# A change to a kernel

A Trainium2 kernel in raw Bass. Each change is traced through the code before it is run; then its result is given, and at the end why.

## The inputs

From the reference program:

~~~python
kernel_name = 'mk_decoder_postln_d1_seqx_r8_844c80'
~~~

The reference program's inputs, by name, type and shape:

~~~text
x: float32 [4, 256, 256]
ctx_512: float32 [4, 256, 64]
L0_attn_W_Q: float32 [16, 128, 256]
L0_attn_W_K: float32 [16, 128, 256]
L0_attn_W_V: float32 [16, 128, 256]
L0_attn_W_O: float32 [16, 256, 128]
L0_xattn_Wq: float32 [64, 64]
L0_xattn_Wk: float32 [64, 64]
L0_xattn_gamma_raw: float32 []
L0_ffn_gate_weight: float32 [32, 256]
L0_ffn_gate_up_proj: float32 [32, 192, 256]
L0_ffn_down_proj: float32 [32, 256, 96]
L0_ffn_similarity: float32 [32, 32]
~~~

## The kernel

This version passes the check below.

~~~python
from contextlib import ExitStack
import concourse.bass as bass
from concourse import mybir
F32 = mybir.dt.float32
F32R = mybir.dt.float32r
U32 = mybir.dt.uint32
ALU = mybir.AluOpType
ACT = mybir.ActivationFunctionType
AX = mybir.AxisListType
P = 128
BATCH, SEQ, D = 4, 256, 256
TOK = BATCH * SEQ
TILES = TOK // P
KC = D // P
HEADS, DH = 16, 128
PAIRS = HEADS // 2
CTX = 64
TOPK_ADJ = int(SEQ * 0.3)
E, FF = 32, 96
TOP, PRIM = 8, 4
FT = E * FF // P
FG = 3
FSTEPS = FT // FG
BLK = 512
NBLK = TOK // BLK
NEG = -1.0e9
EPS = 1.0e-5
SCALE = float(DH) ** -0.5
ROUNDS = (TOPK_ADJ + 7) // 8
def fills_of_slot(n):
    return {0: [("q", 1)], 1: [("k", 1), ("v", 1)], 2: [("q", 2)], 3: [("k", 2), ("v", 2)],
            4: [("q", 3)], 5: [("v", 3), ("k", 3)], 6: [("q", 0)], 7: [("k", 0), ("v", 0)]}[n]
PER_PAIR = sum(len(fills_of_slot(n)) for n in range(8))
FIRST = [("q", 0), ("k", 0), ("v", 0)]
AT_SLOT = [sum(len(fills_of_slot(m)) for m in range(n)) for n in range(8)]
ORDER = {f: n for n, f in enumerate(FIRST)}
ORDER.update({f: len(FIRST) + AT_SLOT[n] + m
              for n in range(8) for m, f in enumerate(fills_of_slot(n)) if f[1]})
def program(nc, x_tok, x_t, w_qk, w_v, w_o, ctx_t, w_ctx, gamma_raw, gate_t, w_ffn, sim_t, out):
    ctx = ExitStack()
    with ctx:
        def sb(name, shape, dt=F32):
            return ctx.enter_context(nc.sbuf_tensor(name, shape, dt))
        def pair(name, shape):
            return sb(name + "_hi", shape, F32R), sb(name + "_lo", shape, F32R)
        def ps(name, shape):
            return ctx.enter_context(nc.psum_tensor(name, shape, F32))
        def sem(name):
            return ctx.enter_context(nc.semaphore(name))
        ident = sb("ident", [P, P])
        mask = sb("mask", [P, 2 * P])
        iota_e = sb("iota_e", [P, E])
        xs = sb("xs", [P, TILES, D])
        xt_hi, xt_lo = pair("xt", [P, KC, TOK])
        one = sb("one", [P, 1])
        zero = sb("zero", [P, 1])
        adj = sb("adj", [P, TILES * SEQ])
        gam = sb("gam", [P, 4])
        stats = sb("stats", [P, TILES, 6])
        mv = sb("mv", [P, TILES, 2])
        vare, std, rstd = sb("vare", [P, TILES]), sb("std", [P, TILES]), sb("rstd", [P, TILES])
        gate_raw = sb("gate_raw", [P, KC, E])
        gate_hi, gate_lo = pair("gate", [P, KC, E])
        blockdiag = sb("blockdiag", [P, P])
        wf_raw = [sb(f"wf_raw{i}", [P, 6 * P]) for i in range(FG)]
        wf = [pair(f"wf{i}", [P, 6 * P]) for i in range(FG)]
        att = ExitStack()
        def att_sb(name, shape, dt=F32):
            return att.enter_context(nc.sbuf_tensor(name, shape, dt))
        def att_pair(name, shape):
            return att_sb(name + "_hi", shape, F32R), att_sb(name + "_lo", shape, F32R)
        xt_raw = att_sb("xt_raw", [P, KC, TOK])
        raw_a, raw_b = att_sb("raw_a", [P, 2, KC, P]), att_sb("raw_b", [P, 2, KC, P])
        raw_v = att_sb("raw_v", [P, KC, 2 * P])
        raw_o = [att_sb("raw_o0", [P, D]), att_sb("raw_o1", [P, D])]
        wa_hi, wa_lo = att_pair("wa", [P, 2, KC, P])
        wb_hi, wb_lo = att_pair("wb", [P, 2, KC, P])
        wv_hi, wv_lo = att_pair("wv", [P, KC, 2 * P])
        wo = [att_pair("wo0", [P, D]), att_pair("wo1", [P, D])]
        qk = [att_pair("qk0", [P, 2, BLK]), att_pair("qk1", [P, 2, BLK])]
        v_hi, v_lo = att_pair("v", [P, TILES, 2 * DH])
        s_masked_sb = att_sb("s_masked_sb", [P, 3 * P])
        row_max, neg_max = att_sb("row_max", [P, 2]), att_sb("neg_max", [P, 2])
        row_sum, inv_sum = att_sb("row_sum", [P, 2]), att_sb("inv_sum", [P, 2])
        probs, probs_n = att_sb("probs", [P, 3 * P]), [att_sb(f"probs_n{i}", [P, 3 * P]) for i in range(2)]
        pt_hi, pt_lo = att_pair("pt", [P, 3 * P])
        z_hi, z_lo = att_pair("z", [P, 2 * P])
        ctx_sb = att_sb("ctx_sb", [CTX, TOK])
        wctx_sb = att_sb("wctx_sb", [CTX, 2, CTX])
        cq, ck = att_sb("cq", [CTX, TOK]), att_sb("ck", [CTX, TOK])
        sims = att_sb("sims", [P, TILES * SEQ])
        topk_work = [att_sb("topk_work0", [P, SEQ]), att_sb("topk_work1", [P, SEQ])]
        topk_8 = att_sb("topk_8", [P, 8])
        att.close()
        x1 = sb("x1", [P, TILES, D])
        mixed = sb("mixed", [P, TILES, D])
        logits, shifted = sb("logits", [P, TILES, E]), sb("shifted", [P, TILES, E])
        top_v, top_s = sb("top_v", [P, TILES, TOP]), sb("top_s", [P, TILES, TOP])
        top_i, top_if = sb("top_i", [P, TILES, TOP], U32), sb("top_if", [P, TILES, TOP])
        exp_all, exp_top = sb("exp_all", [P, TILES, E]), sb("exp_top", [P, TILES, TOP])
        sum_all, inv_all = sb("sum_all", [P, TILES]), sb("inv_all", [P, TILES])
        sum_top, inv_top = sb("sum_top", [P, TILES]), sb("inv_top", [P, TILES])
        sum_top_c = sb("sum_top_c", [P, TILES])
        prob_top, route_w = sb("prob_top", [P, TILES, TOP]), sb("route_w", [P, TILES, TOP])
        onehot = sb("onehot", [P, TILES, TOP, E])
        onehot_t = sb("onehot_t", [P, TILES, P])
        sec_each = sb("sec_each", [P, TILES, TOP - PRIM, E])
        sec_w = sb("sec_w", [P, TILES, E])
        cand = sb("cand", [P, TILES, PRIM, E])
        best = sb("best", [P, TILES, E])
        moved = [sb(f"moved{i}", [P, TILES, E]) for i in range(PRIM + 1)]
        is_best = sb("is_best", [P, TILES, PRIM, E])
        take = sb("take", [P, TILES, PRIM, E])
        taken, prim_w = sb("taken", [P, TILES, PRIM]), sb("prim_w", [P, TILES, PRIM])
        prim_each = sb("prim_each", [P, TILES, PRIM, E])
        prim_all, kept = sb("prim_all", [P, TILES, E]), sb("kept", [P, TILES, E])
        combine = sb("combine", [P, TILES, E])
        combine_t = sb("combine_t", [E, TOK])
        cw = [sb(f"cw{i}", [P, TOK]) for i in range(FG)]
        silu_g = [sb(f"silu_g{i}", [P, BLK]) for i in range(2)]
        silu_c = [sb(f"silu_c{i}", [P, BLK]) for i in range(2)]
        h_sb = [sb(f"h_sb{i}", [P, BLK]) for i in range(2)]
        h = [pair(f"h{i}", [P, BLK]) for i in range(3)]
        y_sb = sb("y_sb", [P, TILES, D])
        combine_dram = nc.dram_tensor("combine_dram", [E, TOK], F32, kind="Internal").ap()
        acc = [ps(f"acc{b}", [P, 2, D]) for b in range(BATCH)]
        bank_f, bank_s = ps("bank_f", [P, BLK]), ps("bank_s", [P, BLK])
        bank_t, bank_z = ps("bank_t", [P, BLK]), ps("bank_z", [P, BLK])
        sim_banks = [bank_f, bank_s, bank_t, bank_z]
        in_x, in_xt, in_ctx, in_wctx, in_gam = (sem(f"in_{n}") for n in ("x", "xt", "ctx", "wctx", "gam"))
        in_gate, in_sim = sem("in_gate"), sem("in_sim")
        PIECES = "abvop"
        w_in, w_hi_done, w_lo_done = ({k: sem(f"w{k}_{s}") for k in PIECES} for s in ("in", "hi_done", "lo_done"))
        const_made, const_zero = sem("const_made"), sem("const_zero")
        xt_hi_done, xt_lo_done = sem("xt_hi_done"), sem("xt_lo_done")
        ctx_proj, ctx_proj_sb = sem("ctx_proj"), sem("ctx_proj_sb")
        sims_ready, sims_copied, sig_done, adj_scaled = (sem(n) for n in ("sims_ready", "sims_copied", "sig_done", "adj_scaled"))
        gam_sig, gam_done = sem("gam_sig"), sem("gam_done")
        seeded = sem("seeded")
        passed_pool, passed_dve = sem("passed_pool"), sem("passed_dve")
        filled, fill_hi, fill_lo = sem("filled"), sem("fill_hi"), sem("fill_lo")
        scored, masked, neg_done, exp_done = (sem(n) for n in ("scored", "masked", "neg_done", "exp_done"))
        inv_done, norm_done, turned = sem("inv_done"), sem("norm_done"), sem("turned")
        pt_hi_done, pt_lo_done, pv_done = sem("pt_hi_done"), sem("pt_lo_done"), sem("pv_done")
        z_hi_done, z_lo_done, projected = sem("z_hi_done"), sem("z_lo_done"), sem("projected")
        topk_step = sem("topk_step")
        ln_step, std_done, eps_done = sem("ln_step"), sem("std_done"), sem("eps_done")
        adj_sum, x1_done, mixed_done, x2_done = (sem(n) for n in ("adj_sum", "x1_done", "mixed_done", "x2_done"))
        x2_turned, x2t_hi_done, x2t_lo_done = sem("x2_turned"), sem("x2t_hi_done"), sem("x2t_lo_done")
        gate_hi_done, gate_lo_done, logits_done = sem("gate_hi_done"), sem("gate_lo_done"), sem("logits_done")
        route, exps_done, onehot_turned, onehot_sb, cand_done = (sem(n) for n in ("route", "exps_done", "onehot_turned", "onehot_sb", "cand_done"))
        bd_made = sem("bd_made")
        seeded2, combine_turned, combine_sb, combine_out = (sem(n) for n in ("seeded2", "combine_turned", "combine_sb", "combine_out"))
        wf_in, wf_hi_done, wf_lo_done, cw_in = ([sem(f"{n}{i}") for i in range(FG)] for n in ("wf_in", "wf_hi", "wf_lo", "cw_in"))
        gu_done, silu_done, silu_c_done, h_done, h_hi_done, h_lo_done, down_done = (
            sem(n) for n in ("gu_done", "silu_done", "silu_c_done", "h_done", "h_hi_done", "h_lo_done", "down_done"))
        y_done, y_out = sem("y_done"), [sem(f"y_out{b}") for b in range(BATCH)]
        def wait(eng, semaphore, value):
            if not isinstance(value, int) or value > 0:
                eng.wait_ge(semaphore, value)
        def settle(eng):
            eng.sem_inc(passed_pool if eng is nc.gpsimd else passed_dve, 1)
        raw_of = {"a": raw_a[:].rearrange("p s c e -> p (s c e)"), "b": raw_b[:].rearrange("p s c e -> p (s c e)"),
                  "v": raw_v[:].rearrange("p c e -> p (c e)"), "o": raw_o[0][:], "p": raw_o[1][:]}
        hi_of = {"a": wa_hi[:].rearrange("p s c e -> p (s c e)"), "b": wb_hi[:].rearrange("p s c e -> p (s c e)"),
                 "v": wv_hi[:].rearrange("p c e -> p (c e)"), "o": wo[0][0][:], "p": wo[1][0][:]}
        lo_of = {"a": wa_lo[:].rearrange("p s c e -> p (s c e)"), "b": wb_lo[:].rearrange("p s c e -> p (s c e)"),
                 "v": wv_lo[:].rearrange("p c e -> p (c e)"), "o": wo[0][1][:], "p": wo[1][1][:]}
        def piece_dram(k, q):
            if k == "v":
                return w_v[bass.ds(q, 1)].rearrange("o p n -> p (o n)")
            src, head = (w_qk if k in "ab" else w_o), 2 * q + (k in "bp")
            return src[bass.ds(head, 1)].rearrange("o p n -> p (o n)")
        SPLIT_SLOT = {3: ("a", 1), 5: ("v", 1), 4: ("p", 0), 7: ("b", 1), 0: ("o", 0)}
        LAG_PV, LAG_OUT = 2, 3
        def item_loop(eng, slot):
            for k in range(LAG_OUT):
                slot(k, k, 0, lambda lag, k=k: k >= lag, True)
            with eng.Fori(0, PAIRS - 1) as q:
                for k in range(LAG_OUT, LAG_OUT + 8):
                    slot(q * 8 + k, k % 8, q + k // 8, lambda lag: True, True)
            for k in range(LAG_OUT, LAG_OUT + 8):
                slot(8 * (PAIRS - 1) + k, k % 8, PAIRS - 1, lambda lag, k=k: k - lag < 8, False)
        def fills_in(n, q, live, more):
            fills = [f for f in fills_of_slot(n) if live(0) and (more or f[1])]
            return fills, PER_PAIR * q + len(FIRST) + AT_SLOT[n]
        def fill_views(what, f):
            if what == "v":
                return v_hi[:, 2 * f:2 * f + 2, :], v_lo[:, 2 * f:2 * f + 2, :]
            hi, lo = qk[f % 2]
            s = "qk".index(what)
            return hi[:, s, :], lo[:, s, :]
        def fill_src(what):
            return bank_f[:] if what != "v" else bank_f[:].rearrange("p (t e) -> p t e", t=2)
        def turn_bank(t):
            return [bank_s, bank_t, bank_z, bank_f][t // 2][:, (t % 2) * 2 * P:(t % 2 + 1) * 2 * P].rearrange("p (c n) -> p c n", c=KC)
        def turned_batch(b):
            return [bank_s, bank_t, bank_z, bank_f][b][:].rearrange("p (t c n) -> p t c n", t=2, c=KC)
        def of_batch(xt, b):
            return xt[:, :, b * SEQ:(b + 1) * SEQ].rearrange("p c (t n) -> p t c n", t=2)
        G, U = [bank_f, bank_t], [bank_s, bank_z]
        def split_at_slot(k, s, K, last, split):
            if k == 4 and not last:
                split(0, s + 1)
            elif k == 0 and not isinstance(K, int):
                split(1, s)
            elif k == 2:
                split(2, s)
        def ffn_loop(eng, slot):
            slot(0, 0, 0, False)
            slot(1, 1, 0, False)
            with eng.Fori(0, FSTEPS - 1) as s:
                for k in range(2, 2 * FG + 2):
                    slot(s * 2 * FG + k, k % (2 * FG), s + k // (2 * FG), False)
            for k in range(2, 2 * FG + 2):
                slot(2 * FG * (FSTEPS - 1) + k, k % (2 * FG), FSTEPS - 1, True)
        block = ctx.enter_context(nc.Block())
        @block.sync
        def _(sp):
            def load_piece(k, q):
                wait(sp, w_lo_done[k], q)
                sp.dma_start(raw_of[k], piece_dram(k, q)).then_inc(w_in[k], 16)
            sp.dma_start(ctx_sb[:], ctx_t).then_inc(in_ctx, 16)
            sp.dma_start(wctx_sb[:], w_ctx).then_inc(in_wctx, 16)
            sp.dma_start(gam[:, 0:1], gamma_raw.to_broadcast([P, 1])).then_inc(in_gam, 16)
            sp.dma_start(xt_raw[:], x_t).then_inc(in_xt, 16)
            load_piece("a", 0)
            load_piece("v", 0)
            sp.dma_start(xs[:], x_tok.rearrange("(t p) d -> p t d", p=P)).then_inc(in_x, 16)
            for k in "bop":
                load_piece(k, 0)
            sp.dma_start(gate_raw[:], gate_t).then_inc(in_gate, 16)
            sp.wait_ge(const_zero, 2)
            for i in range(PRIM):
                sp.dma_start(blockdiag[i * E:(i + 1) * E, i * E:(i + 1) * E], sim_t).then_inc(in_sim, 16)
            for i in range(FG):
                sp.dma_start(wf_raw[i][:], w_ffn[i]).then_inc(wf_in[i], 16)
            with sp.Fori(1, PAIRS) as q:
                for k in "avbop":
                    load_piece(k, q)
            sp.wait_ge(combine_sb, 1)
            sp.dma_start(combine_dram, combine_t[:]).then_inc(combine_out, 16)
            sp.wait_ge(combine_out, 16)
            def load_cw(i, row_of):
                at = 0
                while at < P:
                    expert, inside = divmod(i * P + at, FF)
                    n = min(FF - inside, P - at)
                    src = combine_dram[bass.ds(row_of(expert), 1), :].to_broadcast([n, TOK])
                    sp.dma_start(cw[i][at:at + n, :], src).then_inc(cw_in[i], 16)
                    at += n
            for i in range(FG):
                load_cw(i, lambda expert: expert)
            with sp.Fori(1, FSTEPS) as s:
                for i in range(FG):
                    sp.wait_ge(wf_lo_done[i], s)
                    sp.dma_start(wf_raw[i][:], w_ffn[bass.ds(s * FG + i, 1)].rearrange("o p n -> p (o n)"))\
                        .then_inc(wf_in[i], 16)
                    sp.wait_ge(silu_c_done, s * 2 * FG - 2 * FG + 2 * i + 2)
                    load_cw(i, lambda expert: s * 4 + expert)
            for b in range(BATCH):
                sp.wait_ge(y_done, 2 * b + 2)
                sp.dma_start(out[b * SEQ:(b + 1) * SEQ].rearrange("(t p) d -> p t d", p=P),
                             y_sb[:, 2 * b:2 * b + 2, :]).then_inc(y_out[b], 16)
            for b in range(BATCH):
                sp.wait_ge(y_out[b], 16)
        @block.gpsimd
        def _(pool):
            pool.memset(ident[:], 0.0).then_inc(const_zero, 1)
            pool.memset(blockdiag[:], 0.0).then_inc(const_zero, 1)
            pool.memset(mask[:], 0.0).then_inc(const_zero, 1)
            pool.memset(one[:], 1.0).then_inc(const_zero, 1)
            pool.memset(zero[:], 0.0).then_inc(const_zero, 1)
            pool.wait_ge(const_zero, 5)
            pool.affine_select(out=ident[:], in_=ident[:], compare_op=ALU.not_equal, fill=1.0, base=0,
                               pattern=[[-1, P]], channel_multiplier=1).then_inc(const_made, 1)
            pool.affine_select(out=mask[:, P:], in_=mask[:, P:], compare_op=ALU.is_ge, fill=NEG, base=0,
                               pattern=[[-1, P]], channel_multiplier=1).then_inc(const_made, 1)
            pool.iota(iota_e[:], pattern=[[1, E]], base=0, channel_multiplier=0,
                      allow_small_or_imprecise_dtypes=True).then_inc(const_made, 1)
            def round_to_hi(dst, src):
                return pool.tensor_scalar(dst, src, one[0:src.shape[0], 0:1], zero[0:src.shape[0], 0:1], ALU.mult, ALU.add)
            def split_hi(k, q, free=None):
                pool.wait_ge(w_in[k], (q + 1) * 16)
                if free is not None:
                    pool.wait_ge(*free)
                settle(pool)
                round_to_hi(hi_of[k], raw_of[k]).then_inc(w_hi_done[k], 1)
            for k in "avbo":
                split_hi(k, 0)
            for b in range(BATCH):
                pool.wait_ge(sig_done, b + 1)
                pool.wait_ge(gam_done, 1)
                part = slice(2 * b * SEQ, 2 * (b + 1) * SEQ)
                pool.tensor_scalar(adj[:, part], adj[:, part],
                                   gam[:, 2:3], zero[:, 0:1], ALU.mult, ALU.add).then_inc(adj_scaled, 1)
            pool.wait_ge(in_sim, 16 * PRIM)
            pool.affine_select(out=blockdiag[:], in_=blockdiag[:], compare_op=ALU.not_equal, fill=1.0, base=0,
                               pattern=[[-1, P]], channel_multiplier=1).then_inc(bd_made, 1)
            pool.wait_ge(in_gate, 16)
            round_to_hi(gate_hi[:].rearrange("p c e -> p (c e)"), gate_raw[:].rearrange("p c e -> p (c e)")).then_inc(gate_hi_done, 1)
            def slot(N, n, q, live, more):
                if live(0):
                    dst = probs_n[n % 2]
                    pool.wait_ge(inv_done, N + 1)
                    wait(pool, turned, N - 1)
                    settle(pool)
                    pool.tensor_scalar(dst[:, 0:P], probs[:, 0:P], inv_sum[:, 0:1], zero[:, 0:1],
                                       ALU.mult, ALU.add).then_inc(norm_done, 1)
                    pool.tensor_scalar(dst[:, P:], probs[:, P:], inv_sum[:, 1:2], zero[:, 0:1],
                                       ALU.mult, ALU.add).then_inc(norm_done, 1)
                k, ahead = SPLIT_SLOT.get(n, (None, 0))
                if k and live(0) and (more or not ahead) and not (isinstance(N, int) and N == 0):
                    free = {"a": (filled, PER_PAIR * q + ORDER["k", 1] + 1),
                            "v": (filled, PER_PAIR * q + ORDER["v", 3] + 1),
                            "b": (filled, PER_PAIR * q + ORDER["k", 3] + 1),
                            "o": (projected, q * 8 - 4), "p": (projected, q * 8 + 1)}[k]
                    split_hi(k, q + ahead, free)
                    pool.wait_ge(w_hi_done[k], q + ahead + 1)
                    pool.tensor_tensor(lo_of[k], raw_of[k], hi_of[k].bitcast(F32), ALU.subtract).then_inc(w_lo_done[k], 1)
            item_loop(pool, slot)
            def split_ffn(i, s):
                pool.wait_ge(wf_in[i], (s + 1) * 16)
                settle(pool)
                round_to_hi(wf[i][0][:], wf_raw[i][:]).then_inc(wf_hi_done[i], 1)
            for i in range(FG - 1):
                split_ffn(i, 0)
            def ffn_slot(K, k, s, last):
                if last and k < 2:
                    return
                i, c = k // 2, k % 2
                pool.wait_ge(cw_in[i], s * 32 + 32)
                pool.wait_ge(silu_done, K + 1)
                wait(pool, h_done, K - 1)
                pool.tensor_tensor(silu_c[k % 2][:], silu_g[k % 2][:], cw[i][:, c * BLK:(c + 1) * BLK],
                                   ALU.mult).then_inc(silu_c_done, 1)
                split_at_slot(k, s, K, last, split_ffn)
            ffn_loop(pool, ffn_slot)
        @block.scalar
        def _(act):
            for n, dst in enumerate((cq, cq, ck, ck)):
                if n % 2 == 0:
                    act.wait_ge(ctx_proj, n + 1)
                    act.activation(dst[:, 0:BLK], acc[n][0:CTX].rearrange("p a b -> p (a b)"), ACT.Copy).then_inc(ctx_proj_sb, 1)
            act.wait_ge(in_gam, 16)
            act.activation(gam[:, 1:2], gam[:, 0:1], ACT.Sigmoid).then_inc(gam_sig, 1)
            for b in range(BATCH):
                act.wait_ge(sims_copied, b + 1)
                part = slice(2 * b * SEQ, 2 * (b + 1) * SEQ)
                act.activation(adj[:, part], sims[:, part], ACT.Sigmoid, scale=1.0 / 16).then_inc(sig_done, 1)
            for c in range(NBLK):
                act.wait_ge(in_xt, 16)
                act.activation(xt_hi[:, :, c * BLK:(c + 1) * BLK], xt_raw[:, :, c * BLK:(c + 1) * BLK], ACT.Copy).then_inc(xt_hi_done, 1)
            def fill_copy(what, f, index):
                act.wait_ge(filled, index + 1)
                act.activation(fill_views(what, f)[0], fill_src(what), ACT.Copy).then_inc(fill_hi, 1)
            for index, (what, f) in enumerate(FIRST):
                fill_copy(what, f, index)
            def slot(N, n, q, live, more):
                fills, base = fills_in(n, q, live, more)
                if live(LAG_OUT):
                    act.wait_ge(pv_done, N - LAG_OUT + 1)
                    act.activation(z_hi[:], bank_z[:, 0:2 * P], ACT.Copy).then_inc(z_hi_done, 1)
                if live(LAG_PV):
                    act.wait_ge(turned, N - LAG_PV + 1)
                    act.activation(pt_hi[:], bank_t[:, 0:3 * P], ACT.Copy).then_inc(pt_hi_done, 1)
                if fills:
                    fill_copy(*fills[0], base)
                if live(0):
                    act.wait_ge(neg_done, N + 1)
                    wait(act, norm_done, N * 2)
                    for j, (lo, hi) in enumerate(((0, P), (P, 3 * P))):
                        act.activation(probs[:, lo:hi], s_masked_sb[:, lo:hi], ACT.Exp, bias=neg_max[:, j:j + 1],
                                       scale=SCALE, accum_out=row_sum[:, j:j + 1]).then_inc(exp_done, 1)
                if len(fills) > 1:
                    fill_copy(*fills[1], base + 1)
            item_loop(act, slot)
            act.wait_ge(eps_done, 1)
            act.activation(std[:], vare[:], ACT.Sqrt).then_inc(std_done, 1)
            act.wait_ge(eps_done, 2)
            act.activation(std[:], vare[:], ACT.Sqrt).then_inc(std_done, 1)
            for b in range(BATCH):
                act.wait_ge(x2_turned, 2 * b + 2)
                act.activation(of_batch(xt_hi, b), turned_batch(b), ACT.Copy).then_inc(x2t_hi_done, 1)
            act.wait_ge(route, 3)
            act.activation(exp_all[:], shifted[:], ACT.Exp).then_inc(exps_done, 1)
            act.activation(exp_top[:], top_s[:], ACT.Exp).then_inc(exps_done, 1)
            def ffn_slot(K, k, s, last):
                if not (last and k < 2):
                    act.wait_ge(gu_done, K + 1)
                    wait(act, silu_c_done, K - 1)
                    act.activation(silu_g[k % 2][:], G[k % 2][:], ACT.Silu).then_inc(silu_done, 1)
                if not isinstance(K, int) or K >= 1:
                    if last and k == 1:
                        return
                    act.wait_ge(h_done, K)
                    act.activation(h[(k - 1) % 3][0][:], h_sb[(k - 1) % 2][:], ACT.Copy).then_inc(h_hi_done, 1)
            ffn_loop(act, ffn_slot)
            act.wait_ge(eps_done, 3)
            act.activation(std[:], vare[:], ACT.Sqrt).then_inc(std_done, 1)
        @block.vector
        def _(dve):
            for n, dst in enumerate((cq, cq, ck, ck)):
                if n % 2 == 1:
                    dve.wait_ge(ctx_proj, n + 1)
                    dve.tensor_copy(dst[:, BLK:], acc[n][0:CTX].rearrange("p a b -> p (a b)")).then_inc(ctx_proj_sb, 1)
            dve.wait_ge(gam_sig, 1)
            dve.tensor_scalar(gam[:, 2:3], gam[:, 1:2], 0.5, None, ALU.mult).then_inc(gam_done, 1)
            dve.tensor_scalar(gam[:, 3:4], gam[:, 1:2], -1.0, 2.0, ALU.mult, ALU.add).then_inc(gam_done, 1)
            for b in range(BATCH):
                dve.wait_ge(sims_ready, 2 * b + 2)
                dve.tensor_copy(sims[:, 2 * b * SEQ:2 * (b + 1) * SEQ], sim_banks[b][:]).then_inc(sims_copied, 1)
            def minus_hi(dst, src, hi):
                return dve.tensor_tensor(dst, src, hi.bitcast(F32), ALU.subtract)
            def split_lo(k, q):
                dve.wait_ge(w_hi_done[k], q + 1)
                minus_hi(lo_of[k], raw_of[k], hi_of[k]).then_inc(w_lo_done[k], 1)
            for c in range(NBLK):
                dve.wait_ge(xt_hi_done, c + 1)
                part = slice(c * BLK, (c + 1) * BLK)
                minus_hi(xt_lo[:, :, part], xt_raw[:, :, part], xt_hi[:, :, part]).then_inc(xt_lo_done, 1)
                split_lo("av"[c], 0)
            def fill_rest(what, f, index):
                dve.wait_ge(fill_hi, index + 1)
                hi, lo = fill_views(what, f)
                minus_hi(lo, fill_src(what), hi).then_inc(fill_lo, 1)
            for index, (what, f) in enumerate(FIRST):
                fill_rest(what, f, index)
            split_lo("b", 0)
            split_lo("o", 0)
            dve.wait_ge(gate_hi_done, 1)
            minus_hi(gate_lo[:], gate_raw[:], gate_hi[:]).then_inc(gate_lo_done, 1)
            dve.wait_ge(adj_scaled, BATCH)
            STEPS = 2 * ROUNDS + 1
            def topk(t, j):
                base = t * STEPS if not isinstance(t, int) else t * STEPS
                if j:
                    dve.wait_ge(topk_step, base + j)
                    settle(dve)
                tile = sims[:, bass.ds(t * SEQ, SEQ)]
                if j == 0:
                    ins = dve.tensor_copy(topk_work[0][:], tile)
                elif j == STEPS - 1:
                    last = (TOPK_ADJ - 1) % 8
                    view = adj[:, bass.ds(t * SEQ, SEQ)]
                    ins = dve.scalar_tensor_tensor(out=view, in0=tile, scalar=topk_8[:, last:last + 1], in1=view,
                                                   op0=ALU.is_ge, op1=ALU.mult)
                elif j % 2:
                    ins = dve.max(topk_8[:], topk_work[(j // 2) % 2][:])
                else:
                    ins = dve.match_replace(out=topk_work[(j // 2) % 2][:], in_to_replace=topk_8[:],
                                            in_values=topk_work[(j // 2 + 1) % 2][:], imm_value=-3.0e38)
                ins.then_inc(topk_step, 1)
            TOPK_OF = {3: (0, 3), 4: (3, 6), 5: (6, 9), 6: (9, 12), 7: (12, 15), 0: (15, 17), 1: (17, 19), 2: (19, STEPS)}
            def slot(N, n, q, live, more):
                fills, base = fills_in(n, q, live, more)
                first, end = TOPK_OF[n]
                steps = [(q if n >= LAG_OUT or not more else q - 1, j) for j in range(first, end)] if live(LAG_OUT) else []
                def one_step():
                    if steps:
                        topk(*steps.pop(0))
                if live(LAG_OUT):
                    dve.wait_ge(z_hi_done, N - LAG_OUT + 1)
                    minus_hi(z_lo[:], bank_z[:, 0:2 * P], z_hi[:]).then_inc(z_lo_done, 1)
                one_step()
                if live(LAG_PV):
                    dve.wait_ge(pt_hi_done, N - LAG_PV + 1)
                    minus_hi(pt_lo[:], bank_t[:, 0:3 * P], pt_hi[:]).then_inc(pt_lo_done, 1)
                one_step()
                if len(fills) > 1:
                    fill_rest(*fills[0], base)
                if live(0):
                    dve.wait_ge(scored, N + 1)
                    wait(dve, exp_done, N * 2)
                    settle(dve)
                    dve.tensor_tensor_reduce(out=s_masked_sb[:, 0:P], in0=bank_s[:, 0:P], in1=mask[:, P:], scale=1.0,
                                             scalar=-3.0e38, op0=ALU.add, op1=ALU.max, accum_out=row_max[:, 0:1]).then_inc(masked, 1)
                    dve.tensor_tensor_reduce(out=s_masked_sb[:, P:], in0=bank_s[:, P:3 * P], in1=mask[:], scale=1.0,
                                             scalar=-3.0e38, op0=ALU.add, op1=ALU.max, accum_out=row_max[:, 1:2]).then_inc(masked, 1)
                    dve.wait_ge(masked, N * 2 + 2)
                    dve.tensor_scalar(neg_max[:], row_max[:], -SCALE, None, ALU.mult).then_inc(neg_done, 1)
                one_step()
                if fills:
                    fill_rest(*fills[-1], base + len(fills) - 1)
                if live(0):
                    dve.wait_ge(exp_done, N * 2 + 2)
                    wait(dve, norm_done, N * 2)
                    dve.reciprocal(inv_sum[:], row_sum[:]).then_inc(inv_done, 1)
                while steps:
                    one_step()
            item_loop(dve, slot)
            count = [0]
            def link(ins):
                count[0] += 1
                ins.then_inc(ln_step, 1)
                dve.wait_ge(ln_step, count[0])
            def moments(src):
                for t in range(TILES):
                    ins = dve.bn_stats(stats[:, t, :], src(t))
                link(ins)
                for t in range(TILES):
                    ins = dve.bn_aggr(mv[:, t, :], stats[:, t, :])
                link(ins)
                dve.tensor_scalar(vare[:], mv[:, :, 1], EPS, None, ALU.add).then_inc(eps_done, 1)
            def inverse(n):
                dve.wait_ge(std_done, n)
                link(dve.reciprocal(rstd[:], std[:]))
            dve.wait_ge(projected, BATCH * HEADS)
            moments(lambda t: acc[t // 2][:, t % 2, :])
            inverse(1)
            for t in range(TILES):
                dve.tensor_scalar(x1[:, t, :], acc[t // 2][:, t % 2, :], mv[:, t, 0:1], rstd[:, t:t + 1],
                                  ALU.subtract, ALU.mult).then_inc(x1_done, 1)
            for t in range(TILES):
                dve.wait_ge(x1_done, t + 1)
                dve.wait_ge(adj_sum, 2 * (t // 2) + 2)
                dve.scalar_tensor_tensor(out=mixed[:, t, :], in0=x1[:, t, :], scalar=gam[:, 3:4],
                                         in1=sim_banks[t // 2][:, (t % 2) * SEQ:(t % 2 + 1) * SEQ],
                                         op0=ALU.mult, op1=ALU.add).then_inc(mixed_done, 1)
            dve.wait_ge(mixed_done, TILES)
            moments(lambda t: mixed[:, t, :])
            inverse(2)
            for t in range(TILES):
                dve.tensor_scalar(xs[:, t, :], mixed[:, t, :], mv[:, t, 0:1], rstd[:, t:t + 1],
                                  ALU.subtract, ALU.mult).then_inc(x2_done, 1)
            for b in range(BATCH):
                dve.wait_ge(x2t_hi_done, b + 1)
                minus_hi(of_batch(xt_lo, b), turned_batch(b), of_batch(xt_hi, b)).then_inc(x2t_lo_done, 1)
            dve.wait_ge(logits_done, 1)
            link(dve.tensor_copy(logits[:], bank_f[:, 0:TILES * E].rearrange("p (t e) -> p t e", e=E)))
            for t in range(TILES):
                ins = dve.max(top_v[:, t, :], logits[:, t, :])
            link(ins)
            for t in range(TILES):
                ins = dve.max_index(top_i[:, t, :], top_v[:, t, :], logits[:, t, :])
            ins.then_inc(route, 1)
            first = top_v[:, :, 0:1]
            dve.tensor_tensor(shifted[:], logits[:], first.to_broadcast([P, TILES, E]), ALU.subtract).then_inc(route, 1)
            dve.tensor_tensor(top_s[:], top_v[:], first.to_broadcast([P, TILES, TOP]), ALU.subtract).then_inc(route, 1)
            dve.wait_ge(route, 1)
            link(dve.tensor_copy(top_if[:], top_i[:]))
            iota_b = iota_e[:].rearrange("p (a e) -> p a e", a=1).to_broadcast([P, TILES * TOP, E])
            idx_b = top_if[:].rearrange("p t (k a) -> p (t k) a", a=1).to_broadcast([P, TILES * TOP, E])
            dve.tensor_tensor(onehot[:].rearrange("p t k e -> p (t k) e"), idx_b, iota_b, ALU.is_equal).then_inc(route, 1)
            dve.wait_ge(exps_done, 2)
            link(dve.tensor_reduce(sum_all[:], exp_all[:], AX.X, ALU.add))
            link(dve.reciprocal(inv_all[:], sum_all[:]))
            def col(a, n):
                return a[:].rearrange("p (t o) -> p t o", o=1).to_broadcast([P, TILES, n])
            link(dve.tensor_tensor(prob_top[:], exp_top[:], col(inv_all, TOP), ALU.mult))
            link(dve.tensor_reduce(sum_top[:], prob_top[:], AX.X, ALU.add))
            link(dve.tensor_scalar(sum_top_c[:], sum_top[:], 1.0e-12, None, ALU.max))
            link(dve.reciprocal(inv_top[:], sum_top_c[:]))
            link(dve.tensor_tensor(route_w[:], prob_top[:], col(inv_top, TOP), ALU.mult))
            for t in range(TILES):
                w_b = route_w[:, t, PRIM:].rearrange("p (k a) -> p k a", a=1).to_broadcast([P, TOP - PRIM, E])
                ins = dve.tensor_tensor(sec_each[:, t], onehot[:, t, PRIM:, :], w_b, ALU.mult)
            link(ins)
            link(dve.tensor_reduce(sec_w[:], sec_each[:].rearrange("p t k e -> p t e k"), AX.X, ALU.add))
            dve.wait_ge(onehot_turned, TILES)
            for half in range(2):
                dve.tensor_copy(onehot_t[:, 4 * half:4 * half + 4, :],
                                (bank_s if half == 0 else bank_t)[:].rearrange("p (t n) -> p t n", t=4)).then_inc(onehot_sb, 1)
            for half in range(2):
                dve.wait_ge(cand_done, 4 * half + 4)
                ins = dve.tensor_copy(cand[:, 4 * half:4 * half + 4].rearrange("p t k e -> p (t k e)"), (bank_z if half == 0 else bank_f)[:])
            link(ins)
            link(dve.tensor_reduce(best[:], cand[:].rearrange("p t k e -> p t e k"), AX.X, ALU.max))
            link(dve.scalar_tensor_tensor(out=moved[0][:], in0=best[:], scalar=0.5, in1=sec_w[:], op0=ALU.is_ge, op1=ALU.mult))
            dve.tensor_tensor(kept[:], sec_w[:], moved[0][:], ALU.subtract)
            for i in range(PRIM):
                ins = dve.tensor_tensor(is_best[:, :, i, :], cand[:, :, i, :], best[:], ALU.is_equal)
            link(ins)
            for i in range(PRIM):
                link(dve.tensor_tensor(take[:, :, i, :], is_best[:, :, i, :], moved[i][:], ALU.mult))
                if i < PRIM - 1:
                    link(dve.tensor_tensor(moved[i + 1][:], moved[i][:], take[:, :, i, :], ALU.subtract))
            link(dve.tensor_reduce(taken[:], take[:], AX.X, ALU.add))
            link(dve.tensor_tensor(prim_w[:], taken[:], route_w[:, :, 0:PRIM], ALU.add))
            for t in range(TILES):
                w_b = prim_w[:, t].rearrange("p (k a) -> p k a", a=1).to_broadcast([P, PRIM, E])
                ins = dve.tensor_tensor(prim_each[:, t], onehot[:, t, 0:PRIM, :], w_b, ALU.mult)
            link(ins)
            link(dve.tensor_reduce(prim_all[:], prim_each[:].rearrange("p t k e -> p t e k"), AX.X, ALU.add))
            dve.tensor_tensor(combine[:], prim_all[:], kept[:], ALU.add).then_inc(route, 1)
            dve.wait_ge(combine_turned, TILES)
            dve.tensor_copy(combine_t[:, 0:BLK], bank_s[0:E, :])
            dve.tensor_copy(combine_t[:, BLK:], bank_t[0:E, :]).then_inc(combine_sb, 1)
            def split_ffn(i, s):
                dve.wait_ge(wf_hi_done[i], s + 1)
                minus_hi(wf[i][1][:], wf_raw[i][:], wf[i][0][:]).then_inc(wf_lo_done[i], 1)
            for i in range(FG - 1):
                split_ffn(i, 0)
            def ffn_slot(K, k, s, last):
                if not (last and k < 2):
                    dve.wait_ge(silu_c_done, K + 1)
                    wait(dve, h_lo_done, K - 1)
                    dve.tensor_tensor(h_sb[k % 2][:], U[k % 2][:], silu_c[k % 2][:], ALU.mult).then_inc(h_done, 1)
                if (not isinstance(K, int) or K >= 1) and not (last and k == 1):
                    dve.wait_ge(h_hi_done, K)
                    minus_hi(h[(k - 1) % 3][1][:], h_sb[(k - 1) % 2][:], h[(k - 1) % 3][0][:]).then_inc(h_lo_done, 1)
                split_at_slot(k, s, K, last, split_ffn)
            ffn_loop(dve, ffn_slot)
            dve.wait_ge(down_done, FT * NBLK)
            moments(lambda t: acc[t // 2][:, t % 2, :])
            inverse(3)
            for t in range(TILES):
                dve.tensor_scalar(y_sb[:, t, :], acc[t // 2][:, t % 2, :], mv[:, t, 0:1], rstd[:, t:t + 1],
                                  ALU.subtract, ALU.mult).then_inc(y_done, 1)
        @block.tensor
        def _(pe):
            def three(dst, a, b, start, stop, first_of=True):
                (ah, al), (bh, bl) = a, b
                pe.matmul(dst, ah, bh, start=start, stop=False, skip_group_check=True)
                pe.matmul(dst, ah, bl, start=False, stop=False, skip_group_check=True)
                return pe.matmul(dst, al, bh, start=False, stop=stop, skip_group_check=True)
            pe.wait_ge(in_ctx, 16)
            pe.wait_ge(in_wctx, 16)
            for n in range(4):
                pe.matmul(acc[n][0:CTX].rearrange("p a b -> p (a b)"), wctx_sb[:, n // 2, :],
                          ctx_sb[:, (n % 2) * BLK:(n % 2 + 1) * BLK], start=True, stop=True).then_inc(ctx_proj, 1)
            pe.wait_ge(ctx_proj_sb, 4)
            for t in range(TILES):
                b = t // 2
                pe.matmul(sim_banks[t // 2][:, (t % 2) * SEQ:(t % 2 + 1) * SEQ], cq[:, t * P:(t + 1) * P],
                          ck[:, b * SEQ:(b + 1) * SEQ], start=True, stop=True).then_inc(sims_ready, 1)
            pe.wait_ge(in_x, 16)
            pe.wait_ge(const_made, 3)
            def seed(t):
                return pe.matmul(acc[t // 2][:, t % 2, :], ident[:], xs[:, t, :], start=(t % 2 == 0), stop=(t % 2 == 1),
                                 skip_group_check=True)
            for t in range(TILES):
                ins = seed(t)
            ins.then_inc(seeded, 1)
            def fill(what, f, index):
                wait(pe, fill_lo, index)
                g = f // 2
                if what == "v":
                    for j in range(2):
                        t = 2 * f + j
                        for c in range(KC):
                            tok = slice(t * P, (t + 1) * P)
                            ins = three(bank_f[:, j * 2 * P:(j + 1) * 2 * P], (xt_hi[:, c, tok], xt_lo[:, c, tok]),
                                        (wv_hi[:, c, :], wv_lo[:, c, :]), j == 0 and c == 0, j == 1 and c == KC - 1)
                else:
                    hi, lo = (wa_hi, wa_lo) if g == 0 else (wb_hi, wb_lo)
                    s, part = "qk".index(what), slice((f % 2) * BLK, (f % 2 + 1) * BLK)
                    for c in range(KC):
                        ins = three(bank_f[:], (hi[:, s, c, :], lo[:, s, c, :]), (xt_hi[:, c, part], xt_lo[:, c, part]),
                                    c == 0, c == KC - 1)
                ins.then_inc(filled, 1)
            pe.wait_ge(sims_copied, BATCH)
            pe.wait_ge(xt_lo_done, NBLK)
            pe.wait_ge(w_lo_done["a"], 1)
            pe.wait_ge(w_lo_done["v"], 1)
            for index, (what, f) in enumerate(FIRST):
                fill(what, f, index)
            def need_weights(what, f, q):
                if (what, f) == ("q", 0):
                    pe.wait_ge(w_lo_done["a"], q + 2)
                elif (what, f) == ("v", 0):
                    pe.wait_ge(w_lo_done["v"], q + 2)
                elif (what, f) == ("q", 2):
                    pe.wait_ge(w_lo_done["b"], q + 1)
            def slot(N, n, q, live, more):
                fills, base = fills_in(n, q, live, more)
                if live(LAG_PV):
                    pe.wait_ge(norm_done, (N - LAG_PV) * 2 + 2)
                    wait(pe, pt_lo_done, N - LAG_PV)
                    for j in range(3):
                        ins = pe.transpose(bank_t[:, j * P:(j + 1) * P], probs_n[n % 2][:, j * P:(j + 1) * P], ident[:])
                    ins.then_inc(turned, 1)
                if len(fills) > 1:
                    need_weights(*fills[0], q)
                    fill(*fills[0], base)
                if live(0):
                    g = n // 2
                    pe.wait_ge(fill_lo, PER_PAIR * q + ORDER["k", g] + 1)
                    wait(pe, masked, N * 2)
                    (hi, lo), off = qk[g % 2], (n % 2) * SEQ
                    for j in range(2):
                        tok, keys = slice(off + j * P, off + (j + 1) * P), slice(off, off + (j + 1) * P)
                        ins = three(bank_s[:, (0, P)[j]:(P, 3 * P)[j]], (hi[:, 0, tok], lo[:, 0, tok]),
                                    (hi[:, 1, keys], lo[:, 1, keys]), j == 0, j == 1)
                    ins.then_inc(scored, 1)
                if len(fills) == 1:
                    need_weights(*fills[0], q)
                    fill(*fills[0], base)
                if live(LAG_OUT):
                    m = (n - LAG_OUT) % 8
                    a, b = m // 4, m % 4
                    pe.wait_ge(z_lo_done, N - LAG_OUT + 1)
                    if b == 0:
                        pe.wait_ge(w_lo_done["op"[a]], q + 1)
                    for j in range(2):
                        part = slice(j * P, (j + 1) * P)
                        ins = three(acc[b][:, j, :], (z_hi[:, part], z_lo[:, part]), (wo[a][0][:], wo[a][1][:]), False, False)
                    ins.then_inc(projected, 1)
                if len(fills) > 1:
                    need_weights(*fills[1], q)
                    fill(*fills[1], base + 1)
                if live(LAG_PV):
                    m = (n - LAG_PV) % 8
                    a, b = m // 4, m % 4
                    pe.wait_ge(pt_lo_done, N - LAG_PV + 1)
                    if a == 0:
                        pe.wait_ge(fill_lo, PER_PAIR * q + ORDER["v", b] + 1)
                    wait(pe, z_lo_done, N - LAG_PV)
                    e = slice(a * DH, (a + 1) * DH)
                    three(bank_z[:, 0:2 * P], (v_hi[:, 2 * b, e], v_lo[:, 2 * b, e]), (pt_hi[:, 0:2 * P], pt_lo[:, 0:2 * P]), True, False)
                    three(bank_z[:, P:2 * P], (v_hi[:, 2 * b + 1, e], v_lo[:, 2 * b + 1, e]),
                          (pt_hi[:, 2 * P:], pt_lo[:, 2 * P:]), False, True).then_inc(pv_done, 1)
            item_loop(pe, slot)
            pe.wait_ge(topk_step, TILES * (2 * ROUNDS + 1))
            for t in range(TILES):
                b, r = t // 2, t % 2
                dst = sim_banks[b]
                for c in range(2):
                    part = dst[:, r * SEQ + c * P:r * SEQ + (c + 1) * P]
                    blk = adj[:, (2 * b + c) * SEQ + r * P:(2 * b + c) * SEQ + (r + 1) * P]
                    pe.matmul(part, blk, ident[:], start=(r == 0 and c == 0), stop=False, skip_group_check=True)
                ins = pe.matmul(dst[:, r * SEQ:(r + 1) * SEQ], ident[:], adj[:, t * SEQ:(t + 1) * SEQ], start=False,
                                stop=True, skip_group_check=True)
                ins.then_inc(adj_sum, 1)
            pe.wait_ge(mixed_done, TILES)
            for t in range(TILES):
                pe.wait_ge(x2_done, t + 1)
                for c in range(KC):
                    ins = pe.transpose(turn_bank(t)[:, c, :], xs[:, t, c * P:(c + 1) * P], ident[:])
                ins.then_inc(x2_turned, 1)
            for t in range(TILES):
                ins = seed(t)
            ins.then_inc(seeded2, 1)
            pe.wait_ge(gate_lo_done, 1)
            pe.wait_ge(x2t_lo_done, BATCH)
            for t in range(TILES):
                tok = slice(t * P, (t + 1) * P)
                for c in range(KC):
                    ins = three(bank_f[:, t * E:(t + 1) * E], (xt_hi[:, c, tok], xt_lo[:, c, tok]), (gate_hi[:, c, :], gate_lo[:, c, :]),
                                t == 0 and c == 0, t == TILES - 1 and c == KC - 1)
            ins.then_inc(logits_done, 1)
            pe.wait_ge(route, 4)
            for t in range(TILES):
                dst = (bank_s if t < 4 else bank_t)[:, (t % 4) * P:(t % 4 + 1) * P]
                pe.transpose(dst, onehot[:, t, 0:PRIM, :].rearrange("p k e -> p (k e)"), ident[:]).then_inc(onehot_turned, 1)
            pe.wait_ge(bd_made, 1)
            for t in range(TILES):
                pe.wait_ge(onehot_sb, t // 4 + 1)
                dst = (bank_z if t < 4 else bank_f)[:, (t % 4) * P:(t % 4 + 1) * P]
                pe.matmul(dst, onehot_t[:, t, :], blockdiag[:], start=(t % 4 == 0), stop=(t % 4 == 3),
                          skip_group_check=True).then_inc(cand_done, 1)
            pe.wait_ge(route, 5)
            for t in range(TILES):
                dst = (bank_s if t < 4 else bank_t)[0:E, (t % 4) * P:(t % 4 + 1) * P]
                pe.transpose(dst, combine[:, t, :], ident[:]).then_inc(combine_turned, 1)
            pe.wait_ge(combine_sb, 1)
            def ffn_slot(K, k, s, last):
                i, c = k // 2, k % 2
                if not (last and k < 2):
                    if c == 0:
                        pe.wait_ge(wf_lo_done[i], s + 1)
                    wait(pe, h_done, K - 1)
                    hi, lo = wf[i]
                    part = slice(c * BLK, (c + 1) * BLK)
                    for g, bank in enumerate((G[k % 2], U[k % 2])):
                        for d in range(KC):
                            w = slice((g * KC + d) * P, (g * KC + d + 1) * P)
                            ins = three(bank[:], (hi[:, w], lo[:, w]), (xt_hi[:, d, part], xt_lo[:, d, part]), d == 0, d == KC - 1)
                    ins.then_inc(gu_done, 1)
                if not isinstance(K, int) or K >= 2:
                    j = ((k - 2) % (2 * FG)) // 2
                    hi, lo = wf[j]
                    pe.wait_ge(h_lo_done, K - 1)
                    hh, hl = h[(k - 2) % 3]
                    for t in range(4):
                        tile, tok = 4 * c + t, slice(t * P, (t + 1) * P)
                        ins = three(acc[tile // 2][:, tile % 2, :], (hh[:, tok], hl[:, tok]), (hi[:, 4 * P:], lo[:, 4 * P:]), False, False)
                    ins.then_inc(down_done, 1)
            ffn_loop(pe, ffn_slot)
_OUT = [((BATCH, SEQ, D), "float32")]
def kernel(x, ctx_512, L0_attn_W_Q, L0_attn_W_K, L0_attn_W_V, L0_attn_W_O, L0_xattn_Wq, L0_xattn_Wk,
           L0_xattn_gamma_raw, L0_ffn_gate_weight, L0_ffn_gate_up_proj, L0_ffn_down_proj, L0_ffn_similarity):
    import numpy as np
    import concourse.bacc as bacc
    from concourse.bass_utils import run_bass_kernel_spmd as run
    def heads_t(w):
        return np.asarray(w).reshape(HEADS, DH, KC, P).transpose(0, 3, 2, 1)
    tokens = np.asarray(x).reshape(TOK, D)
    w_qk = np.stack([heads_t(L0_attn_W_Q), heads_t(L0_attn_W_K)], axis=2).reshape(HEADS, P, -1)
    w_v = heads_t(L0_attn_W_V).reshape(PAIRS, 2, P, KC, DH).transpose(0, 2, 3, 1, 4).reshape(PAIRS, P, -1)
    gate_up = np.asarray(L0_ffn_gate_up_proj).reshape(E, 2, FF, D).transpose(1, 0, 2, 3).reshape(2, FT, P, KC, P)
    w_ffn = np.concatenate([gate_up.transpose(1, 4, 0, 3, 2).reshape(FT, P, -1),
                            np.asarray(L0_ffn_down_proj).transpose(0, 2, 1).reshape(FT, P, D)], axis=2)
    arrays = {
        "x_tok": tokens,
        "x_t": tokens.reshape(TOK, KC, P).transpose(2, 1, 0),
        "w_qk": w_qk,
        "w_v": w_v,
        "w_o": np.asarray(L0_attn_W_O).transpose(0, 2, 1),
        "ctx_t": np.asarray(ctx_512).reshape(TOK, CTX).T,
        "w_ctx": np.stack([np.asarray(L0_xattn_Wq).T, np.asarray(L0_xattn_Wk).T], axis=1),
        "gamma_raw": np.asarray(L0_xattn_gamma_raw).reshape(1, 1),
        "gate_t": np.asarray(L0_ffn_gate_weight).reshape(E, KC, P).transpose(2, 1, 0),
        "w_ffn": w_ffn,
        "sim_t": np.asarray(L0_ffn_similarity).T,
    }
    arrays = {k: np.ascontiguousarray(v) for k, v in arrays.items()}
    nc = bacc.Bacc("TRN2", target_bir_lowering=False, num_devices=1)
    args = {k: nc.dram_tensor(k, v.shape, mybir.dt.from_np(v.dtype), kind="ExternalInput").ap() for k, v in arrays.items()}
    out = nc.dram_tensor("out", [TOK, D], F32, kind="ExternalOutput").ap()
    program(nc, **args, out=out)
    r = run(nc, [arrays], core_ids=[0])
    return r.results[0]["out"].reshape(BATCH, SEQ, D)
~~~

## The check

Each version is built for the chip and then run in the instruction-level simulator with its race detector on. The run must end, and the outputs must be finite and agree with the reference within bounds. A version can fail by a data race, a semaphore race, a deadlock, NaN or inf, wrong values, a read of memory that it has not written, or a refusal by the build. The simulator fills memory that was never written with NaN and refuses most reads of bytes that still belong to an earlier tile. The race detector takes semaphore waits and drains, with what follows from them, as order. Queue order serves between TensorE's matmuls and transposes, except in the row-tile case below; on another engine it does not order a compute instruction's write after an earlier compute instruction's read, whatever the distance. It also counts as data races, when nothing orders them, two engines on one PSUM bank and 32-partition quadrant, reads included; two matmuls from different row tiles of one tiling mode into one bank and quadrant; and two Pool instructions in which different Q7 cores both read or both write the same 16 partitions, the cores being counted from each operand's start partition. A wait on an engine's compute instruction covers its earlier compute instructions. Most reads of SBUF or PSUM bytes last written under another tensor's name are refused, padding included.

## Change 1, to the kernel above

~~~diff
--- before.py
+++ after.py
@@ -28,14 +28,14 @@
 SCALE = float(DH) ** -0.5
 ROUNDS = (TOPK_ADJ + 7) // 8
 def fills_of_slot(n):
-    return {0: [("q", 1)], 1: [("k", 1), ("v", 1)], 2: [("q", 2)], 3: [("k", 2), ("v", 2)],
-            4: [("q", 3)], 5: [("v", 3), ("k", 3)], 6: [("q", 0)], 7: [("k", 0), ("v", 0)]}[n]
+    return {0: [("v", 1)], 1: [("k", 1), ("v", 2)], 2: [("q", 2)], 3: [("k", 2), ("v", 3)],
+            4: [("q", 3)], 5: [("k", 3), ("q", 0)], 6: [("k", 0)], 7: [("v", 0), ("q", 1)]}[n]
 PER_PAIR = sum(len(fills_of_slot(n)) for n in range(8))
-FIRST = [("q", 0), ("k", 0), ("v", 0)]
+FIRST = [("q", 0), ("k", 0), ("v", 0), ("q", 1)]
 AT_SLOT = [sum(len(fills_of_slot(m)) for m in range(n)) for n in range(8)]
 ORDER = {f: n for n, f in enumerate(FIRST)}
 ORDER.update({f: len(FIRST) + AT_SLOT[n] + m
-              for n in range(8) for m, f in enumerate(fills_of_slot(n)) if f[1]})
+              for n in range(8) for m, f in enumerate(fills_of_slot(n)) if f not in FIRST})
 def program(nc, x_tok, x_t, w_qk, w_v, w_o, ctx_t, w_ctx, gamma_raw, gate_t, w_ffn, sim_t, out):
     ctx = ExitStack()
     with ctx:
@@ -171,7 +171,7 @@
                 return w_v[bass.ds(q, 1)].rearrange("o p n -> p (o n)")
             src, head = (w_qk if k in "ab" else w_o), 2 * q + (k in "bp")
             return src[bass.ds(head, 1)].rearrange("o p n -> p (o n)")
-        SPLIT_SLOT = {3: ("a", 1), 5: ("v", 1), 4: ("p", 0), 7: ("b", 1), 0: ("o", 0)}
+        SPLIT_SLOT = {3: ("a", 1), 4: ("p", 0), 5: ("v", 1), 6: ("b", 1), 0: ("o", 0)}
         LAG_PV, LAG_OUT = 2, 3
         def item_loop(eng, slot):
             for k in range(LAG_OUT):
@@ -182,7 +182,7 @@
             for k in range(LAG_OUT, LAG_OUT + 8):
                 slot(8 * (PAIRS - 1) + k, k % 8, PAIRS - 1, lambda lag, k=k: k - lag < 8, False)
         def fills_in(n, q, live, more):
-            fills = [f for f in fills_of_slot(n) if live(0) and (more or f[1])]
+            fills = [f for f in fills_of_slot(n) if live(0) and (more or f not in FIRST)]
             return fills, PER_PAIR * q + len(FIRST) + AT_SLOT[n]
         def fill_views(what, f):
             if what == "v":
~~~

### Trace

1. Hunks in order.
 - `fills_of_slot`: new order v1 | k1,v2 | q2 | k2,v3 | q3 | k3,q0 | k0 | v0,q1. It touches bank_f, qk0/qk1, v_hi/v_lo, `filled`, `fill_hi`, `fill_lo`.
 - `FIRST` gains ("q",1); `ORDER` filters by `f not in FIRST`.
 - `SPLIT_SLOT`: "b" moves from slot 7 to slot 6.
 - `fills_in`: the tail filter becomes `f not in FIRST`.

2. Counts. PER_PAIR = 1+2+1+2+1+2+1+2 = 12, as before. FIRST = 4; AT_SLOT = 0,1,3,4,6,7,9,10. ORDER: q0 0, k0 1, v0 2, q1 3, v1 4, k1 5, v2 6, q2 7, k2 8, v3 9, q3 10, k3 11. Next pair: q0 12, k0 13, v0 14, q1 15, each ORDER+12. Consistent.

3. Tail pair (`more` False, slots 3..7): slot 3 k2,v3; slot 4 q3; slot 5 k3 alone; slots 6 and 7 empty. Bases 4+4=8, 10, 11 stay contiguous. At slot 5 `len(fills)` is 1 on every engine: PE fills after scoring, ACT copies `fills[0]` before Exp, DVE takes `fills[-1]`. All index 11. Slots 0..2 run with `more` True and q=0. Slots 8..10 of the tail have `live(0)` false.

4. Is q1 in slot 7 a use of the right weights? `fill` uses g = f//2 = 0, so q1 reads wa. For q1 of pair q+1, wa must hold pair q+1. `need_weights` has ("q",0) at slot 5 waiting `w_lo_done["a"], q+2`; q1 in slot 7 follows it. In FIRST, `w_lo_done["a"], 1` is awaited. Good.

5. Is wa overwritten too early? Pool at slot 3 waits `filled` >= 12q+ORDER[k,1]+1 = 12q+6, so k1 is filled; the last wa reader of a pair is k1 (5), with q1 (3) before it. Closed by that wait. PE emits k1 in slot 1.

6. v weights: Pool slot 5 waits `filled` >= 12q+ORDER[v,3]+1 = 12q+10; v3 is the last v fill, issued in slot 3. PE waits for v at slot 7 v0, through `need_weights`. Pool's slot 5 comes after its norm of slot 5; that needs PE scoring of slot 5, which precedes v0. No cycle.

7. b weights: Pool slot 6 waits `filled` >= 12q+ORDER[k,3]+1 = 12q+12; k3 is PE slot 5 `fills[0]`, before slot 6. The split is of pair q+1. PE's wait is at q2 in slot 2, `w_lo_done["b"], q+1`. Reload: sp `load_piece("b", q)` waits `w_lo_done[b]` >= q. SP order "avbop" is a,v,b,o,p. The b load of pair q+1 sits behind a and v loads of q+1, which wait on done counts q+1 from pair q's splits; those came earlier. Then o waits `w_lo_done[o], q`, with o split at slot 0, p at slot 4. Loads of q+2 wait on p of q+1 being queued only after p's count q+1, split at slot 4 of pair q. Pool at slot 3 of pair q+1 then waits a(q+2), fine.

8. Slot 5 of a live pair: fills k3 then q0. PE order: transpose; k3 fill before scoring; score item 5; project; then q0 fill. q0 waits "a" q+2, whose pool split is slot 3 after its norm of item 3. No cycle seen. Writes by q0 land in qk0 (f%2=0). Readers of qk0 hold pair slot g=2 (items 4 and 5). `fill_hi` for q0: ACT waits `filled`; the PE fill follows item 5 scoring, so overwriting is ordered behind it by PE order plus the `filled` wait. Closed.

9. k0 at slot 6 (single fill): PE fills after scoring item 6 (qk1); qk0's last reader is item 5. Safe. v0, slot 7, `fills[0]`, filled before scoring.

10. q1 at slot 7, `fills[1]`, after scoring item 7; qk1's readers are items 6,7, done. k1 at slot 1 `fills[0]`, before scoring item 1, which reads qk0; qk1 was last read by item 7 of the previous pair. q2 at slot 2: PE scores item 2 first (qk1), then fills q2 into qk0, last read by item 1. k2 at slot 3 `fills[0]`, same. q3 at slot 4 into qk1: item 3 scored already. k3 slot 5: also later than item 3. All closed by PE order and `filled`.

11. Scoring waits: item 2 needs `fill_lo` >= 12q+6, k1; q1 at 4 is earlier. Item 4 needs k2 (9) covers q2; item 6 k3 (12) covers q3; item 0 next pair needs 12q+2: 12(q-1)+14, covers q0. 

12. v buffer overwrite: are the readers done? PV for (a,b) runs in slot n=m+2: a=0 m=0..3 in slots 2..5, a=1 m=4..7 in slots 6,7,0,1 of the next pair. v block b is last read by m=4+b: v0 slot 6, v1 slot 7, v2 next slot 0, v3 next slot 1. New fills: v0 slot 7 `fills[0]`, after slot 6; v1 at slot 0, after slot 7; v2 at slot 1 `fills[1]`, after slot 0; v3 at slot 3, after slot 1. Each PE fill follows the PV, so the ACT copy after `filled` is ordered.

13. PV reading waits: `fill_lo` >= PER_PAIR*q+ORDER["v",b]+1 when a==0. Slot 2: v0, 3; slot 3: v1, 5; slot 4: v2, 7; slot 5: v3, 10.14. Bank_f reuse: `wait(pe, fill_lo, index)` keeps each fill behind the previous one's DVE read. Two-fill slots are still 1, 3, 5, 7 and single ones 0, 2, 4, 6, so the interleaving with scoring, Exp and masking keeps its shape. At item 7, v0's wait on "v" at q+2 is met by Pool slot 5, which needs only item 5's `inv_done`, `turned` and v3. Nothing there waits on item 7.

15. Weighing. The riskiest new access is the ACT and DVE write of q1 into qk1 at slot 7, followed by v2 at slot 1 over values read at slot 0. Both are closed by PE issuing those fills after the last readers and by the `filled` wait: TensorE matmuls complete in program order, as the Trainium skill states on its TensorE page. No fault was found, so a pass is forecast.

Verdict before the run: it passes the check (chance of passing: 93 in 100).

### Result

The version passed the check.

## Why change 1 passed

A near version deadlocked:

~~~text
DeadlockException: Deadlock detected!
simulate(): machine quiescent with 12 timeline(s) still parked — deadlock:
  The program has branches, so an instruction said to be still to come may never run.
  Core 0: PL is stuck at I-3140 (FusedRegOps, just before kernel.py:282): wa_in (Sem107) is 128 and must be >= 144. Everything found on this core that adds to it has run; SP I-83 (DMACopy, kernel.py:222) is the last in program order.
  Core 0: ACT is stuck at I-768 (Activation, kernel.py:373): norm_done (Sem145) is 118 and must be >= 120. PL I-283 (TensorScalarPtr, kernel.py:308) adds 1 on each pass of its loop, and PL is stuck in that loop at I-3140; 25 more instructions would add to it.
[cut]
~~~

From that version to this one:

~~~diff
--- before.py
+++ after.py
@@ -172,5 +172,5 @@
             src, head = (w_qk if k in "ab" else w_o), 2 * q + (k in "bp")
             return src[bass.ds(head, 1)].rearrange("o p n -> p (o n)")
-        SPLIT_SLOT = {2: ("a", 1), 4: ("v", 1), 3: ("p", 0), 6: ("b", 1), 0: ("o", 0)}
+        SPLIT_SLOT = {3: ("a", 1), 4: ("p", 0), 5: ("v", 1), 6: ("b", 1), 0: ("o", 0)}
         LAG_PV, LAG_OUT = 2, 3
         def item_loop(eng, slot):
~~~

The easiest break is at the last pair: a split with `ahead` 1 must not ask for pair 8, because `load_piece` runs only for pairs 0 to 7. `item_loop` runs slots 0 to 2 with `more` True even at pair 7, since `slot(q * 8 + k, k % 8, q + k // 8, lambda lag: True, True)` reaches q = 6 + 1. Only slots 3 to 7 of pair 7 get `more` False, and `(more or not ahead)` then skips the split. The rule comes from the code.

This version's `SPLIT_SLOT` puts a, v and b at 3, 5 and 6. The near one had `2: ("a", 1)`. At pair 7, `split_hi` then waits for `(q + 1) * 16` with q = 8, which is 144, while eight loads give 128. That is the message's `wa_in` pair. `norm_done` at 118 is 59 items, so Pool stopped after item 58, slot 2 of pair 7; ACT waits for 120 at item 60.

The fills obey the same limit: q0, k0, v0 and q1 of the next pair sit in slots 5, 6 and 7, where `f not in FIRST` drops them for pair 7. That a FIRST fill in slots 0 to 2 would overrun likewise is not run.

On a chip. No chip run of this version is shown, and a pass in the simulator leaves that open.

The trace in hindsight. The forecast was right. Steps 10 and 12 decide the buffer reuse, and their numbers hold. Step 3 is false: "Slots 0..2 run with `more` True and q=0". That is only the prologue; the `Fori` runs them with q from 1 to 7, still with `more` True. That fact broke the near version, and no step followed the `ahead` splits through pair 7. Step 13's "10.14" is its 10 run into the number of step 14; the v3 wait is 12q+10, so the count holds. In step 14's text on item 7, "needs only item 5's `inv_done`, `turned` and v3" is false: `split_hi` also waits for `w_in["v"]`. The pass settles step 8's "No cycle seen" for the simulator.

To carry over. When moving a look-ahead step between slots of a rotated loop, run the last pair by hand: check which slots still get the flag that allows the next pair, and compare the wait's value with the number of loads issued.
